# Normalised window attention, convolution, a grid of convolution cells and scaled convolution

A Trainium2 kernel in raw Bass, and a series of changes to it. Each change is traced through the code, then its result is given.

The kernel takes eight images through window attention, a first convolution, a 4 by 4 grid of convolution cells and a last scaled convolution. Each engine but Pool runs `body(m)` for m from -1 to 7, partly in a hardware loop; a body holds up to 68 conv units, and the `PE_*`, `ACT_*` and `SP_*` tables place other steps, most of them for the next images, between them. TensorE computes the units into `conv_ps`, ScalarE and VectorE empty them into the `P` and `S` buffers, and DMAs copy the halo rows that the next cells need. The first convolution and cell (0, 0) both read `S[2]`, into which VectorE writes two normalised streams per image and Pool then copies halo rows. Semaphores order everything: `c_ready` counts stream quarters, `halo[INPUT]` counts landed copies against the totals of `count_halos`, and `conv_done`, `relu_done` and `vec_relu_done` count units.

## The inputs

The reference program's inputs, by name, type and shape:

~~~text
x: float32 [8, 16, 112, 112]
L0_conv_w_qkv: float32 [48, 16]
L0_conv_w_proj: float32 [16, 16]
L0_conv_b_proj: float32 [16]
L0_conv_rel_pos_h: float32 [7, 1]
L0_conv_rel_pos_w: float32 [7, 1]
L1_conv_weight: float32 [16, 144]
L2_conv_W: float32 [4, 4, 48, 48, 3, 3]
L2_conv_b: float32 [4, 4, 48]
L3_conv_weight_int8: float32 [16, 16, 3, 3]
L3_conv_scale_weight: float32 [16]
L3_conv_bias: float32 [16]
~~~

## The kernel

This version passes the check below. Parts that the changes do not touch are left out, as marked.

~~~python
import numpy as np
import concourse.bass as bass
from concourse import mybir
from contextlib import ExitStack
FP32 = mybir.dt.float32
BF16 = mybir.dt.bfloat16
ALU = mybir.AluOpType
ACT = mybir.ActivationFunctionType
AX = mybir.AxisListType
B, CH, H, W = 8, 16, 112, 112
PW = 4
WPX = PW * PW
BLK = 8
BROWS = H // 4
XW = W // 2
BP = BLK * CH
WROWS = BROWS // PW
CHUNK = PW * XW
NWIN = XW // PW
SUBS = 2
SW = NWIN // SUBS
NSUB = WROWS * SUBS
G = H // 2
HG = G // 2
XP = W + 2
EPS = 1e-5
COLS, ROWS = 4, 4
RIGHT, UP, DOWN = 0, 1, 2
NQ = 4
QG = G // NQ
QX = W // NQ
QN = QG * QX
def cell_outs(col, row):
    if col == COLS - 1:
        return [RIGHT] if row == ROWS - 1 else [DOWN]
    return {0: [DOWN, RIGHT], ROWS - 1: [UP, RIGHT]}.get(row, [DOWN, UP, RIGHT])
def has_pair(col, row):
    return col > 0
def has_single(col, row):
    return col == 0 or 0 < row < ROWS - 1
CELLS = [(c, r) for c in range(COLS) for r in range(ROWS)]
LAST = (COLS - 1, ROWS - 1)
HALF_OF = {(0, 0): 1, (0, 1): 0, (0, 2): 1, (1, 0): 2, (1, 1): 0, (2, 0): 1, (2, 1): 0, (3, 0): 1, (3, 1): 0}
INPUT = ("input", 2)
def out_place(col, row, out):
    if out == RIGHT:
        return ("pair", row, 0)
    if out == UP:
        return ("pair", row - 1, 1)
    return ("half", HALF_OF[col, row]) if (col, row) in HALF_OF else ("pair", 3, 1)
def in_places(col, row):
    if col == 0:
        return [INPUT if row == 0 else out_place(0, row - 1, DOWN)]
    got = [("pair", row, 0), ("pair", row, 1)]
    return got + ([out_place(col, row - 1, DOWN)] if has_single(col, row) else [])
def single_place(col, row):
    return in_places(col, row)[-1]
def strips_of(col, row, u):
    return (u, u + 2) if has_single(col, row) else (2 * u, 2 * u + 1)
BODY = [((2, 2), 1), ((3, 0), 1), ((2, 3), 1), ((3, 1), 1), ((0, 0), 0), ((3, 2), 1), ((0, 1), 0), ((3, 3), 1),
        ((0, 2), 0), ((1, 0), 0), ((0, 3), 0), ((1, 1), 0), ((1, 2), 0), ((2, 0), 0), ((1, 3), 0), ((2, 1), 0)]
EARLY_BODY = [x for x in BODY if not x[1]]
LATE_BODY = [x for x in BODY if x[1]]
def units_of(body):
    return [(cell, o, u) for cell, late in body for o in cell_outs(*cell) for u in range(2)]
UNITS_F, UNITS, UNITS_L = units_of(EARLY_BODY), units_of(BODY), units_of(LATE_BODY)
NF, NB, NL = len(UNITS_F), len(UNITS), len(UNITS_L)
NS = NF + (B - 1) * NB + NL
def body_of(m):
    return (EARLY_BODY if m < 0 else LATE_BODY if m == B - 1 else BODY) if isinstance(m, int) else BODY
def units_in(m):
    return units_of(body_of(m))
def unit_base(m):
    return 0 if isinstance(m, int) and m < 0 else m * NB + NF
def n_dmas(key):
    return 2 if key[0] == "pair" else 6
def count_halos():
    n = {}
    need = {}
    def wrote(m, what, key):
        n[key] = n.get(key, 0) + n_dmas(key)
        need[m, what] = [(key, n[key])]
    for m in range(-1, B):
        if m < B - 1:
            wrote(m, "conv1", INPUT)
            wrote(m, "input", INPUT)
        for (cell, late) in body_of(m):
            need[m, cell] = [(key, n[key]) for key in in_places(*cell)]
            for o in cell_outs(*cell) if cell != LAST else []:
                wrote(m, (cell, o), out_place(*cell, o))
        if m == -1:
            n_first = dict(n)
    return need
HALOS = count_halos()
def halo_values(m, what):
    if isinstance(m, int):
        return [(key, 16 * v) for key, v in HALOS[m, what]]
    got = []
    for (key, v), (_, v1) in zip(HALOS[0, what], HALOS[1, what]):
        for j in range(B - 2):
            assert (key, v + j * (v1 - v)) in HALOS[j, what]
        got.append((key, m * (16 * (v1 - v)) + 16 * v))
    return got
PE_FIRST = {0: [("qkv", 0, 0), ("conv1", 0, 0), ("conv1", 1, 0), ("mean2", 0, 0), ("var2", 0, 0), ("qkv", 1, 0)],
# ... lines 105 to 107 left out
            41: [("mean1", 0, 0)], 42: [("var1", 0, 0), ("mean0", 0, 1)], 43: [("var0", 0, 1)],
            45: [("qkv", 0, 1)], 46: [("conv1", 0, 1)], 47: [("conv1", 1, 1)], 48: [("mean2", 0, 1)],
            49: [("var2", 0, 1)]}
PE_MID = {0: [("qkv", 1, 0)], 4: [("proj", 0, 0), ("qkv", 2, 0)], 10: [("proj", 1, 0), ("qkv", 3, 0)],
          27: [("proj", 2, 0), ("qkv", 4, 0)], 43: [("proj", 3, 0), ("qkv", 5, 0)],
          48: [("proj", 4, 0), ("qkv", 6, 0)], 52: [("proj", 5, 0)], 57: [("proj", 6, 0)], 58: [("mean1", 0, 0)],
          59: [("var1", 0, 0), ("mean0", 0, 1)], 60: [("var0", 0, 1)], 62: [("qkv", 0, 1)],
          63: [("conv1", 0, 1)], 64: [("conv1", 1, 1)], 65: [("mean2", 0, 1)], 66: [("var2", 0, 1)]}
PE_BEFORE = {0: [("qkv", 1, 0)], 4: [("proj", 0, 0), ("qkv", 2, 0)], 10: [("proj", 1, 0), ("qkv", 3, 0)],
             27: [("proj", 2, 0), ("qkv", 4, 0)], 43: [("proj", 3, 0), ("qkv", 5, 0)],
             48: [("proj", 4, 0), ("qkv", 6, 0)], 52: [("proj", 5, 0)], 57: [("proj", 6, 0)],
             58: [("mean1", 0, 0)], 59: [("var1", 0, 0)], 63: [("conv1", 0, 1), ("conv1", 1, 1)],
             64: [("mean2", 0, 1)], 65: [("var2", 0, 1)]}
ACT_FIRST = {0: [("qkv", 0, 0), ("exp", 0, 0), ("qkv", 1, 0), ("exp", 1, 0)], 3: [("exp", 2, 0)],
             5: [("qkv", 2, 0)], 6: [("exp", 3, 0)], 9: [("exp", 4, 0)], 11: [("qkv", 3, 0)],
             12: [("exp", 5, 0)], 16: [("exp", 6, 0)], 19: [("qkv", 4, 0), ("exp", 7, 0)], 23: [("exp", 8, 0)],
             26: [("qkv", 5, 0), ("exp", 9, 0)], 28: [("exp", 10, 0)], 30: [("qkv", 6, 0), ("exp", 11, 0)],
             33: [("exp", 12, 0)], 35: [("exp", 13, 0)], 45: [("qkv", 0, 1)], 46: [("exp", 0, 1)]}
ACT_MID = {0: [("qkv", 1, 0), ("exp", 1, 0)], 2: [("exp", 2, 0)], 4: [("qkv", 2, 0), ("exp", 3, 0)],
           7: [("exp", 4, 0)], 10: [("qkv", 3, 0)], 11: [("exp", 5, 0)], 19: [("exp", 6, 0)],
           26: [("qkv", 4, 0)], 27: [("exp", 7, 0)], 38: [("exp", 8, 0)], 43: [("qkv", 5, 0), ("exp", 9, 0)],
           45: [("exp", 10, 0)], 48: [("qkv", 6, 0), ("exp", 11, 0)], 50: [("exp", 12, 0)], 53: [("exp", 13, 0)],
           62: [("qkv", 0, 1)], 63: [("exp", 0, 1)]}
ACT_BEFORE = {0: [("qkv", 1, 0), ("exp", 1, 0)], 2: [("exp", 2, 0)], 4: [("qkv", 2, 0), ("exp", 3, 0)],
              7: [("exp", 4, 0)], 10: [("qkv", 3, 0)], 11: [("exp", 5, 0)], 19: [("exp", 6, 0)],
              26: [("qkv", 4, 0)], 27: [("exp", 7, 0)], 38: [("exp", 8, 0)], 43: [("qkv", 5, 0), ("exp", 9, 0)],
              45: [("exp", 10, 0)], 48: [("qkv", 6, 0), ("exp", 11, 0)], 50: [("exp", 12, 0)],
              53: [("exp", 13, 0)]}
SP_FIRST = {6: ["xb"], 40: ["xa"]}
SP_MID = {4: ["xb"], 34: ["x3"], 52: ["xa"]}
SP_BEFORE = {4: ["xb"], 34: ["x3"]}
SP_LATE = {34: ["x3"]}
SP_LAST = {NL - 4: ["last"]}
SHARED_MID, SHARED_LATE, SHARED_LAST = [(0, 0), (0, 1), (0, 2), (0, 3)], [(0, 0), (0, 1), (0, 2), (0, 3)], []
def shared_in(m):
    return {-1: [], B - 2: SHARED_LATE, B - 1: SHARED_LAST}.get(m, SHARED_MID) if isinstance(m, int) else SHARED_MID
def n_shared(m, end):
    return sum(cell in shared_in(m) for cell, _, _ in units_in(m)[:end])
def vec_value(m, k):
    per = sum(cell in SHARED_MID for cell, _, _ in UNITS)
    if not isinstance(m, int):
        return m * per + n_shared(m, k + 1)
    return max(min(m, B - 2), 0) * per + (n_shared(B - 2, NB) if m == B - 1 else 0) + n_shared(m, k + 1)
def sides(m, first, mid, before, late={}, last={}):
    return {-1: first, B - 3: before, B - 2: late, B - 1: last}.get(m, mid) if isinstance(m, int) else mid
W_PAIR, W_SINGLE, _n = {}, {}, 0
for _c in CELLS:
    for _o in cell_outs(*_c):
        for _has, _at in ((has_pair, W_PAIR), (has_single, W_SINGLE)):
            if _has(*_c):
                _at[_c, _o] = _n
                _n += 3 * 32
W_ALL = _n
def conv_block(nc, x, wqkv, wproj, bproj, rel_bias, w1, wc, bc, w3, sw3, b3, g_all, ident, out):
    ctx = ExitStack()
    with ctx:
        def sb(name, shape, dt=FP32):
            return ctx.enter_context(nc.sbuf_tensor(name, shape, dt))
        def sem(name):
            return ctx.enter_context(nc.semaphore(name))
        x3_dram = nc.dram_tensor("x3_scratch", [B, 128, QG * W], FP32, kind="Internal").ap()
        prm_dram = nc.dram_tensor("prm_scratch", [2, B * 2 * CH], FP32, kind="Internal").ap()
        amax_dram = nc.dram_tensor("amax_scratch", [128], FP32, kind="Internal").ap()
        P = [sb(f"pair{r}", [128, G, XP]) for r in range(ROWS)]
        S = [sb(f"half{k}", [128, HG, XP]) for k in range(3)]
# ... lines 173 to 183 left out
        XA = sb("x_block", [BP, BROWS * XW])
        XB = sb("stream0", [128, QG, W])
        QKV = sb("qkv", [BP, 2, 3, CHUNK])
        E = sb("scores", [BP, 2, SW, WPX * WPX])
# ... lines 188 to 209 left out
        conv_ps = ctx.enter_context(nc.psum_tensor("conv_banks", [128, 4, 512], FP32))
        side_ps = ctx.enter_context(nc.psum_tensor("side_banks", [128, 3, 512], FP32))
        stat_ps = ctx.enter_context(nc.psum_tensor("stat_bank", [128, 512], FP32))
        relw = E[:, 0, 0, :]
        def stat(k):
            return stat_ps[:, CHUNK + 16 * k:CHUNK + 16 * (k + 1)]
        proj_ps = stat_ps[:, 0:CHUNK]
        E_LEN = SW * WPX * WPX
# ... lines 218 to 221 left out
        def row_max(m):
            return m[:].unsqueeze(2).to_broadcast([BP, SW * WPX, WPX])
        def first_sum(kind, j):
            return conv_ps[0:BP, 2 * (kind == "num") + j % 2, 0:SW * WPX]
        flat = [t[:].rearrange("p g x -> p (g x)") for t in (*P, *S)]
        XF = [flat[t][:, 0:G * W] for t in range(2)]
        VF = flat[2]
        Q = [flat[3].bitcast(BF16)[:, t * G * XP:(t + 1) * G * XP].rearrange("p (g x) -> p g x", g=G)
             for t in range(2)]
        QH = [flat[4 + t].bitcast(BF16).rearrange("p (g x) -> p g x", g=G) for t in range(2)]
# ... lines 232 to 240 left out
        w_in = sem("w_in")
        conv_done = sem("conv_done")
        relu_done = sem("relu_done")
        vec_relu_done = sem("vec_relu_done")
        added = sem("added")
        finished = sem("finished")
        conv1_done = sem("conv1_done")
        added1 = sem("added1")
        moved = sem("moved")
        side_chain = sem("side_chain")
        conv1_chain = sem("conv1_chain")
        main_chain = sem("main_chain")
        held = sem("held")
        sp_held = sem("sp_held")
        pe_held = sem("pe_held")
        pool_held = sem("pool_held")
        norm_sems = [{n: sem(f"{n}{k}") for n in ("meanvar_ready", "mean_done", "spread_ready",
                                                  "var_done", "base_ready", "rstd_done", "norm_ready")}
                     for k in range(4)]
        xn_ready = sem("xn_ready")
        qkv_done = sem("qkv_done")
        qkv_ready = sem("qkv_ready")
        scores_ready = sem("scores_ready")
        exp_done = sem("exp_done")
        att_ready = sem("att_ready")
        first_chain = sem("first_chain")
        first_max_ready = sem("first_max_ready")
        first_den_done = sem("first_den_done")
        first_weighted = sem("first_weighted")
        first_num_done = sem("first_num_done")
        proj_done = sem("proj_done")
        x1_ready = sem("x1_ready")
        c_ready = sem("c_ready")
        x3_stored = sem("x3_stored")
        halo = {("pair", r, g): sem(f"halo_{r}_{g}") for r in range(ROWS) for g in range(2)}
        halo[INPUT] = sem("halo_input")
        halo |= {("half", k): sem(f"halo_half{k}") for k in range(3)}
        amax_ready = sem("amax_ready")
        prm_out = sem("prm_out")
        prm_in = sem("prm_in")
        amax_in = sem("amax_in")
        xf_in = [sem(f"xf_in{t}") for t in range(2)]
        w3_in = sem("w3_in")
        w3_ready = sem("w3_ready")
        q_zeroed = sem("q_zeroed")
        last_chain = sem("last_chain")
        scales_ready = sem("scales_ready")
        v_ready = sem("v_ready")
        q_ready = sem("q_ready")
        q_halo = [[sem(f"q_halo{t}{h}") for h in range(2)] for t in range(2)]
        conv3_done = sem("conv3_done")
        scaled = sem("scaled")
        summed = sem("summed")
        out_stored = sem("out_stored")
        def wait_halos(eng, m, what, kinds=("pair", "half", "input")):
            for key, value in halo_values(m, what):
                if key[0] in kinds:
                    eng.wait_ge(halo[key], value)
        def unit_banks(k):
            return 2 * (k % 2)
        def unit_operands(k, cell, o, u, quarters):
            n = unit_banks(k)
            bias = 3 * CELLS.index(cell) + o
            key = out_place(*cell, o)
            far = has_single(*cell)
            for q in quarters:
                at = slice(32 * q, 32 * q + 32)
                cols = slice(1 + QX * q, 1 + QX * (q + 1))
                b_ap = b_cell[at, bias:bias + 1]
                if key[0] == "half" and far:
                    for h in range(2):
                        yield (S[key[1]][64 * h:64 * h + 32, QG * u:QG * (u + 1), cols],
                               conv_ps[at, n + h, 0:QN].rearrange("p (g j) -> p g j", j=QX), b_ap)
                    continue
                if key[0] == "half":
                    dst = S[key[1]][64 * u:64 * u + 32, :, cols].rearrange("p (b g) j -> p b g j", b=2)
                else:
                    own = P[key[1]][32 * key[2]:32 * key[2] + 32, :, cols]
                    if far:
                        dst = own.rearrange("p (b g) j -> p b g j", b=2)[:, :, QG * u:QG * (u + 1), :]
                    else:
                        dst = own[:, HG * u:HG * (u + 1), :].rearrange("p (b g) j -> p b g j", b=2)
                yield dst, conv_ps[at, n:n + 2, 0:QN].rearrange("p b (g j) -> p b g j", j=QX), b_ap
        def send_half(eng, key):
            T, s = S[key[1]], halo[key]
            for at in (0, 64):
                eng.dma_start(T[at + 32:at + 48, 1:HG], T[at + 16:at + 32, 0:HG - 1]).then_inc(s, 16)
                eng.dma_start(T[at + 48:at + 64, 0:HG - 1], T[at:at + 16, 1:HG]).then_inc(s, 16)
            eng.dma_start(T[96:112, 0], T[16:32, HG - 1]).then_inc(s, 16)
            eng.dma_start(T[48:64, HG - 1], T[64:80, 0]).then_inc(s, 16)
        block = ctx.enter_context(nc.Block())
        @block.sync
        def _(sp):
            def load_x(i):
                if not (isinstance(i, int) and i == 0):
                    sp.wait_ge(xn_ready, i * WROWS)
                for h in range(2):
                    for g in range(NQ):
                        at = 64 * h + 16 * g
                        sp.dma_start(XA[at:at + 16].rearrange("p (y w) -> p y w", w=XW),
                                     x[i][:, BROWS * g:BROWS * (g + 1), XW * h:XW * (h + 1)]).then_inc(x_in, 16)
            def load_xb(i):
                if not (isinstance(i, int) and i == 0):
                    sp.wait_ge(added1, i * NQ)
                for q in range(NQ):
                    for r in range(2):
                        at = 32 * q + 16 * r
                        sp.dma_start(XB[at:at + 16], x[i].rearrange("c (q g r) w -> q r c g w", q=NQ, r=2)[q, r]
                                     ).then_inc(xb_in, 16)
            def send_pair(key):
                T, own, s = P[key[1]], 32 * key[2], halo[key]
                at = 64 + own
                sp.dma_start(T[at:at + 16, 1:G], T[own + 16:own + 32, 0:G - 1]).then_inc(s, 16)
                sp.dma_start(T[at + 16:at + 32, 0:G - 1], T[own:own + 16, 1:G]).then_inc(s, 16)
            def side_step(m, kind):
                if kind == "xb":
                    load_xb(m + 2)
                elif kind == "xa":
                    load_x(m + 3)
                elif kind == "x3":
                    store_x3(m)
                elif kind == "last":
                    sp.wait_ge(conv_done, NS - 4)
                    sp.sem_inc(sp_held, 1)
                    sp.wait_ge(x3_stored, (B - 1) * 16)
                    load_last(0, 0, 4)
                    load_last(1, 4, B - 1)
            def store_x3(i):
                sp.wait_ge(finished, i + 1)
                sp.dma_start(x3_dram[i], X2[:].rearrange("p g w -> p (g w)")).then_inc(x3_stored, 16)
            def load_last(t, first, end):
                for i in range(first, end):
                    o = 32 * (i % 4)
                    sp.dma_start(XF[t][o:o + 32].rearrange("p (q n) -> p q n", q=NQ),
                                 x3_dram[i].rearrange("(q p) n -> p q n", q=NQ)).then_inc(xf_in[t], 16)
            def body(m):
                for k, (cell, o, u) in enumerate(units_in(m)):
                    for kind in sides(m, SP_FIRST, SP_MID, SP_BEFORE, SP_LATE, SP_LAST).get(k, []):
                        side_step(m, kind)
                    if u == 1 and cell != LAST:
                        sp.wait_ge(relu_done, unit_base(m) + k + 1)
                        if cell in shared_in(m):
                            sp.sem_inc(sp_held, 1)
                            sp.wait_ge(vec_relu_done, vec_value(m, k))
                        key = out_place(*cell, o)
                        send_half(sp, key) if key[0] == "half" else send_pair(key)
            load_x(0)
            for dst, src in ((ga[:], g_all), (wq_sb[:], wqkv), (relb[:], rel_bias[0].partition_broadcast(BP)),
                             (relw, rel_bias[1].partition_broadcast(BP)), (wp_sb[:], wproj),
                             (bp_sb[:], bproj), (w_c1[:], w1), (b_cell[:], bc),
                             (swF[:, 0:1], sw3), (swF[:, 1:2], b3), (eye, ident)):
                sp.dma_start(dst, src).then_inc(consts_in, 16)
            sp.dma_start(w_all[:], wc).then_inc(w_in, 16)
            load_xb(0)
            load_x(1)
            sp.wait_ge(zeroed, N_ZERO)
            body(-1)
            with sp.Fori(0, B - 3) as m:
                body(m)
            body(B - 3)
            body(B - 2)
            body(B - 1)
            sp.wait_ge(conv_done, NS)
            sp.dma_start(w3f, w3).then_inc(w3_in, 16)
            store_x3(B - 1)
            sp.wait_ge(x3_stored, B * 16)
            load_last(1, B - 1, B)
            sp.wait_ge(amax_ready, 1)
            for k in range(2):
                sp.dma_start(prm_dram[k].rearrange("(p b) -> p b", p=32), nm3[0:32, 2 + k, :]).then_inc(prm_out, 16)
            sp.dma_start(amax_dram.rearrange("(p b) -> p b", p=128), amx[:]).then_inc(prm_out, 16)
            sp.wait_ge(prm_out, 48)
# ... lines 413 to 418 left out
            for t in range(2):
                for h in range(2):
                    sp.wait_ge(q_ready, t * NQ + (HG // 14 + 1 if h == 0 else NQ))
                    lo, hi = h * HG, (h + 1) * HG
                    top, bot = max(lo, 1), min(hi, G - 1)
                    for o in range(0, 128, 32):
                        sp.dma_start(QH[t][o:o + 16, top:hi, :], Q[t][o + 16:o + 32, top - 1:hi - 1, :]
# ... lines 426 to 440 left out
        def _(pool):
            pool.memset(minus_half[:], -0.5).then_inc(half_set, 1)
            pool.wait_ge(half_set, 1)
            def clear(ap, counted, n):
                if n:
                    pool.wait_ge(counted, n)
                pool.memset(ap, 0.0).then_inc(counted, 1)
                return n + 1
            def rstd(i, k, nm, n):
                p = nm.shape[0]
                s = norm_sems[k]
                pool.wait_ge(s["base_ready"], i + 1)
                nc.gpsimd.tensor_tensor(nm[:, 2], nm[:, 1], minus_half[0:p, 0:n],
                                        ALU.pow).then_inc(s["rstd_done"], 1)
            def rstd_of(i, k):
                rstd(i, k, (nm0, nm1, nm2)[k][:].rearrange("p (k n) -> p k n", n=1), 1)
            rstd_of(0, 0)
            n = 0
            for T in (P[0], P[2], P[3], *S, P[1]):
                rows = T.shape[1]
                if T is P[1]:
                    pool.wait_ge(first_num_done, NSUB)
                n = clear(T[:, :, 0:XP:XP - 1], zeroed, n)
                for at, g in (((32, 0), (96, rows - 1)) if rows == HG else
                              ((64, 0), (96, 0), (64, rows - 1), (96, rows - 1))):
                    n = clear(T[at:at + 32, g, 1:XP - 1], zeroed, n)
            pool.wait_ge(zeroed, n)
            assert n == N_ZERO
            def send_input(i, which):
                pool.wait_ge(c_ready, i * 2 * NQ + (which + 1) * NQ)
                pool.sem_inc(pool_held, 1)
                send_half(pool, INPUT)
            rstd_of(0, 1)
            send_input(0, 0)
            rstd_of(1, 0)
            with pool.Fori(0, B - 2) as b:
                rstd_of(b, 2)
                send_input(b, 1)
                rstd_of(b + 1, 1)
                send_input(b + 1, 0)
                rstd_of(b + 2, 0)
            rstd_of(B - 2, 2)
            send_input(B - 2, 1)
            rstd_of(B - 1, 1)
            send_input(B - 1, 0)
            rstd_of(B - 1, 2)
            send_input(B - 1, 1)
            pool.wait_ge(added, B)
            n = 0
            for t in range(2):
                for T in (Q[t], QH[t]):
                    n = clear(T[:, :, 0:XP:XP - 1], q_zeroed, n)
                for g in (0, G - 1):
                    n = clear(QH[t][:, g, 1:XP - 1], q_zeroed, n)
            pool.wait_ge(q_zeroed, n)
            rstd(0, 3, nm3[:], B)
        @block.scalar
        def _(act):
            def side_step(m, kind, k):
                i = m + 2
                if kind == "qkv":
                    act.wait_ge(qkv_done, i * WROWS + k + 1)
                    if isinstance(m, int) and m == -2:
                        act.wait_ge(first_weighted, SUBS * max(k - 1, 0))
                    else:
                        act.wait_ge(att_ready, i * NSUB + SUBS * max(k - 1, 0))
                    nc.scalar.activation(QKV[:, k % 2], side_ps[0:BP, :, 0:CHUNK], ACT.Copy
                                         ).then_inc(qkv_ready, 1)
                else:
                    act.wait_ge(scores_ready, i * NSUB + k + 1)
                    e = first_E[k % 4] if isinstance(m, int) and m == -2 else E[:, k % 2]
                    nc.scalar.activation(e, e, ACT.Exp).then_inc(exp_done, 1)
# ... lines 513 to 526 left out
            def body(m):
                for k, (cell, o, u) in enumerate(units_in(m)):
                    for kind, j, d in sides(m, ACT_FIRST, ACT_MID, ACT_BEFORE).get(k, []):
                        side_step(m + d, kind, j)
                    empty(m, k, cell, o, u)
# ... lines 532 to 558 left out
        def _(pe):
            def mean_step(i, k, mv, gmat, p, n=1):
                s = norm_sems[k]
                pe.wait_ge(s["meanvar_ready"], i + 1)
                nc.tensor.matmul(stat(k)[0:p, 0:n], gmat, mv[:, 0:n], start=True, stop=True).then_inc(s["mean_done"], 1)
            def var_step(i, k, mv, gmat, p, n=1):
                s = norm_sems[k]
                pe.wait_ge(s["spread_ready"], i + 1)
                nc.tensor.matmul(stat(k)[0:p, 0:2 * n], gmat, mv[:, 0:2 * n], start=True, stop=True
                                 ).then_inc(s["var_done"], 1)
            def conv1(i, attending, half):
                if half == 0:
                    wait_halos(pe, i - 1, "conv1")
                    pe.wait_ge(qkv_ready, (i + 1) * WROWS + attending)
                else:
                    pe.wait_ge(added1, i * NQ + 1)
                pe.sem_inc(pe_held, 1)
                a, b = 2 * half, 2 * half + 1
                for xs in ((a, b), (b, a)):
                    for kx in range(3):
                        for s in range(NQ):
                            at = slice(64 * (s // 2), 64 * (s // 2) + 64)
                            xq = xs[s // 2]
                            rhs = S[INPUT[1]][at, QG * (s % 2):QG * (s % 2 + 1), QX * xq + kx:QX * (xq + 1) + kx]
                            done = nc.tensor.matmul(side_ps[32 * s:32 * s + 32, xq % 3, 0:QN],
                                                    w_c1[at, 32 * kx:32 * kx + 32], rhs, start=kx == 0, stop=kx == 2)
                done.then_inc(conv1_done, 1)
            def side_step(m, kind, k):
                i = m + 2
                if kind == "mean0":
                    if not (isinstance(i, int) and i == 0):
                        pe.wait_ge(norm_sems[1]["spread_ready"], i)
                        pe.sem_inc(pe_held, 1)
                    mean_step(i, 0, mv0, ga[:], BP)
                elif kind == "var0":
                    if not (isinstance(i, int) and i == 0):
                        pe.wait_ge(norm_sems[1]["base_ready"], i)
                        pe.sem_inc(pe_held, 1)
                    var_step(i, 0, mv0, ga[:], BP)
                elif kind == "mean1":
                    mean_step(i, 1, mv1, ga[:], BP)
                elif kind == "var1":
                    var_step(i, 1, mv1, ga[:], 128)
                elif kind == "mean2":
                    mean_step(m + 1, 2, mv2, ga[:], 128)
                elif kind == "var2":
                    var_step(m + 1, 2, mv2, ga[:], 128)
                elif kind == "conv1":
                    conv1(m + 1, 0 if isinstance(m, int) and m == B - 2 else 1, k)
                elif kind == "qkv":
                    pe.wait_ge(xn_ready, i * WROWS + k + 1)
                    pe.wait_ge(qkv_ready, i * WROWS + k)
                    if k and not (isinstance(m, int) and m == -2):
                        pe.wait_ge(added1, (m + 2) * NQ)
                    rhs = att[:, k % 3, :].rearrange("p (i w j) -> p w i j", i=PW, j=PW)
                    for o in range(3):
                        done = nc.tensor.matmul(side_ps[0:BP, o, 0:CHUNK], wq_sb[:, o, :], rhs, start=True, stop=True)
                    done.then_inc(qkv_done, 1)
                else:
                    pe.wait_ge(att_ready, i * NSUB + SUBS * (k + 1))
                    if not (isinstance(i, int) and i == 0 and k == 0):
                        pe.wait_ge(x1_ready, i * WROWS + k)
                    rhs = att[:, k % 3].rearrange("p (w g r j) -> p r g w j", g=2, r=2, j=PW)
                    for h in range(2):
                        dst = proj_ps.rearrange("p (g x) -> p g x", g=2)[:, :, XW * h:XW * (h + 1)]
                        for r in range(2):
                            done = nc.tensor.matmul(dst, wp_sb[:, h, r], rhs[:, r], start=r == 0, stop=r == 1)
                    done.then_inc(proj_done, 1)
            def conv_unit(m, k, cell, o, u, first):
                row = cell[1]
                n = unit_banks(k)
                if first:
                    wait_halos(pe, m, cell, ("pair",))
                if not (isinstance(m, int) and m < 0 and k < 2):
                    pe.wait_ge(relu_done, unit_base(m) + k - 1)
# ... lines 634 to 654 left out
                if single and first:
                    wait_halos(pe, m, cell, ("half",))
                if single and (first or not has_pair(*cell)):
                    pe.sem_inc(pe_held, 1)
                T = S[single_place(*cell)[1]] if single else None
                for kx in range(3) if single else []:
# ... lines 661 to 668 left out
            def body(m):
                seen = None
                for k, (cell, o, u) in enumerate(units_in(m)):
                    for kind, j, d in sides(m, PE_FIRST, PE_MID, PE_BEFORE).get(k, []):
                        side_step(m + d, kind, j)
                    if cell == (0, 0) and cell != seen:
                        wait_halos(pe, m, "input")
                    conv_unit(m, k, cell, o, u, cell != seen).then_inc(conv_done, 1)
                    seen = cell
            pe.wait_ge(consts_in, N_CONST * 16)
            def first_sums(kind, j, done_sem):
                e = first_E[j % 4].rearrange("p w (a b) -> p (w a) b", b=WPX)
                for b in range(WPX):
                    done = nc.tensor.matmul(first_sum(kind, j), eye, e[:, :, b], start=b == 0, stop=b == WPX - 1)
                done.then_inc(done_sem, 1)
# ... lines 684 to 686 left out
            def first_den(j):
                pe.wait_ge(exp_done, j + 1)
                if j >= 2:
                    pe.wait_ge(att_ready, j - 1)
                first_sums("den", j, first_den_done)
# ... lines 692 to 735 left out
        def _(dve):
            class Chain:
                def __init__(self, s, per_image):
                    self.s, self.per, self.n, self.i = s, per_image, 0, 0
                def start(self, i):
                    self.i, self.n = i, 0
                def inc(self, ins):
                    self.n += 1
                    return ins.then_inc(self.s, 1)
                def wait(self):
                    dve.wait_ge(self.s, self.i * self.per + self.n)
                def hold(self):
                    self.wait()
                    dve.sem_inc(held, 1)
                def end(self):
                    assert self.n == self.per, self.n
            side = Chain(side_chain, SIDE_CHAIN)
            second = Chain(conv1_chain, CONV1_CHAIN)
# ... lines 754 to 756 left out
            def centre(i, k, ch, mv, dev, n=1):
                s = norm_sems[k]
                p = mv.shape[0]
                dve.wait_ge(s["mean_done"], i + 1)
                ch.inc(nc.vector.tensor_tensor(dev, mv[:, 0:n], stat(k)[0:p, 0:n], ALU.subtract))
                ch.wait()
                ch.inc(nc.vector.tensor_tensor(dev, dev, dev, ALU.mult))
                ch.wait()
                nc.vector.tensor_tensor(mv[:, n:2 * n], mv[:, n:2 * n], dev, ALU.add).then_inc(s["spread_ready"], 1)
# ... lines 766 to 776 left out
            def norm(i, k, ch, mv, dev, nm, n=1):
                centre(i, k, ch, mv, dev, n)
                spread(i, k, ch, nm, n)
            def block_stats(k, rows, st, mv, ch):
                for c in range(NQ):
                    ch.inc(nc.vector.bn_stats(st[:, c, :], rows[:, c * QN:(c + 1) * QN]))
                ch.hold()
                nc.vector.bn_aggr(mv[:], st[:].rearrange("p c k -> p (c k)")).then_inc(norm_sems[k]["meanvar_ready"], 1)
            def normalise_chunk(i, k):
                if k == 0:
                    dve.wait_ge(norm_sems[0]["norm_ready"], i + 1)
                    dve.sem_inc(held, 1)
                dve.wait_ge(proj_done, i * WROWS + max(k - 2, 0))
                nc.vector.tensor_scalar(att[:, k % 3], XA[:, k * CHUNK:(k + 1) * CHUNK], nm0[:, 2:3], nm0[:, 3:4],
                                        ALU.mult, ALU.add).then_inc(xn_ready, 1)
            def normalise_stream(n, nm, i, last_read=None):
                X = (XB, X1)[n - 1]
                dve.wait_ge(norm_sems[n]["norm_ready"], i + 1)
                if n == 1 and last_read is not None:
                    dve.sem_inc(held, 1)
                    dve.wait_ge(conv_done, last_read)
                for q in range(NQ):
                    at = slice(32 * q, 32 * q + 32)
                    h, lo = q // 2, QG * (q % 2)
                    nc.vector.tensor_scalar(S[INPUT[1]][64 * h:64 * h + 32, lo:lo + QG, 1:W + 1], X[at], nm[at, 2:3],
                                            nm[at, 3:4], ALU.mult, ALU.add).then_inc(c_ready, 1)
            def empty(m, cells):
                for k, (cell, o, u) in enumerate(units_in(m)):
                    if cell not in cells:
                        continue
                    dve.wait_ge(conv_done, unit_base(m) + k + 1)
                    for dst, src, b_ap in unit_operands(k, cell, o, u, range(2, NQ)):
                        done = nc.vector.tensor_scalar(dst, src, b_ap, 0.0, ALU.add, ALU.max)
                    done.then_inc(vec_relu_done, 1)
            def products(i, j, ch, e):
# ... lines 812 to 816 left out
                q = QKV[:, k % 2, 0, lo:hi].rearrange("p (w a) -> p w a", a=WPX).unsqueeze(3).to_broadcast(shape)
                key = QKV[:, k % 2, 1, lo:hi].rearrange("p (w a) -> p w a", a=WPX).unsqueeze(2).to_broadcast(shape)
                e4 = e.rearrange("p w (a b) -> p w a b", a=WPX)
                ch.inc(nc.vector.tensor_tensor(e4, q, key, ALU.mult))
                ch.wait()
                ch.inc(nc.vector.tensor_tensor(e, e, relb[:].unsqueeze(1).to_broadcast([BP, SW, WPX * WPX]), ALU.add))
                ch.wait()
            def scores(i, j, ch, e, m):
                ea = e.rearrange("p w (a b) -> p (w a) b", a=WPX)
                products(i, j, ch, e)
                dve.wait_ge(scores_ready, i * NSUB + j)
                ch.inc(nc.vector.tensor_reduce(m[:], ea, AX.X, ALU.max))
                ch.wait()
                nc.vector.tensor_tensor(ea, ea, row_max(m), ALU.subtract).then_inc(scores_ready, 1)
# ... lines 831 to 847 left out
            def residual(i, k):
                dve.wait_ge(proj_done, i * WROWS + k + 1)
                if k == 0:
                    dve.sem_inc(held, 1)
                    dve.wait_ge(xb_in, (i + 1) * N_LOAD * 16)
                rows = XB[:].rearrange("p g w -> p (g w)")[:, k * CHUNK:(k + 1) * CHUNK]
                nc.vector.scalar_tensor_tensor(rows, proj_ps, bp_sb[:, 0:1], rows, ALU.add, ALU.add
                                               ).then_inc(x1_ready, 1)
            def stream_stats(ch, X, st):
                rows = X[:].rearrange("p g w -> p (g w)")
                for c in range(NQ):
                    ch.inc(nc.vector.bn_stats(st[:, c, :], rows[:, c * QN:(c + 1) * QN]))
            def first_weigh(j):
                k, s = divmod(j, SUBS)
                lo, hi = s * SW * WPX, (s + 1) * SW * WPX
                e4 = first_E[j % 4].rearrange("p w (a b) -> p w a b", a=WPX)
                v = QKV[:, k % 2, 2, lo:hi].rearrange("p (w a) -> p w a", a=WPX).unsqueeze(2).to_broadcast([BP, SW, WPX, WPX])
                dve.wait_ge(first_den_done, j + 1)
                nc.vector.tensor_tensor(e4, e4, v, ALU.mult).then_inc(first_weighted, 1)
            def first_divide(j):
                k, s = divmod(j, SUBS)
                lo, hi = s * SW * WPX, (s + 1) * SW * WPX
                if j:
                    dve.wait_ge(att_ready, j)
                first.inc(nc.vector.reciprocal(den[:], first_sum("den", j)))
                dve.wait_ge(first_num_done, j + 1)
                first.wait()
                nc.vector.tensor_tensor(att[:, k % 3, lo:hi], first_sum("num", j), den[:], ALU.mult).then_inc(att_ready, 1)
# ... lines 876 to 926 left out
            def finish(m, i):
# ... lines 928 to 935 left out
                main_.inc(nc.vector.tensor_reduce(cur3[:, 2:3], rows, AX.X, ALU.max))
                nc.vector.tensor_reduce(cur3[:, 3:4], rows, AX.X, ALU.min).then_inc(finished, 1)
                main_.hold()
                main_.inc(nc.vector.bn_aggr(cur3[:, 0:2], st3[:].rearrange("p c k -> p (c k)")))
# ... lines 940 to 943 left out
            def move_stream(i):
                if not (isinstance(i, int) and i == 0):
                    dve.wait_ge(x3_stored, i * 16)
                nc.vector.tensor_copy(X2[:], X1[:]).then_inc(moved, 1)
            def body(m):
                early, late = isinstance(m, int) and m < 0, isinstance(m, int) and m >= B - 2
                if late:
                    if m < B - 1:
                        add_conv1(m + 1)
                        empty(m, SHARED_LATE[:-1])
                        finish(m, m)
                        empty(m, SHARED_LATE[-1:])
                        move_stream(m + 1)
                    else:
                        empty(m, SHARED_LAST)
                        finish(m, m)
                    return
                i = m + 2
                side.start(i - 1)
                scores(i, 0, side, E[:, 0], mx)
                add_conv1(m + 1)
                for j in range(NSUB):
                    if j % SUBS == 0 and j // SUBS + 1 < WROWS:
                        normalise_chunk(i, j // SUBS + 1)
                    if j + 1 < NSUB:
                        scores(i, j + 1, side, E[:, (j + 1) % 2], mx)
                    weigh(i, j)
                    if not early:
                        if 4 <= j < 8:
                            empty(m, SHARED_MID[j - 4:j - 3])
                        if j == 6:
                            finish(m, m)
                    if j == 9:
                        move_stream(m + 1)
                    if j > SUBS and j % SUBS == 1:
                        residual(i, j // SUBS - 1)
                last_read = unit_base(m) + 1 + units_in(m).index(((1, 1), RIGHT, 1))
                more = not (isinstance(m, int) and m == B - 3)
                turn(i, side, last_read, more)
                if more:
                    side.end()
# ... lines 985 to 1009 left out
            last.wait()
            nc.vector.tensor_reduce(amx[:], ext[:, 0, :], AX.X, ALU.max).then_inc(amax_ready, 1)
            dve.wait_ge(w3_in, 16)
            dve.wait_ge(conv_done, NS)
# ... lines 1014 to 1040 left out
N_CONST = 11
N_LOAD = 2 * NQ
N_ZERO = 5 * ROWS + 3 * 3
N_QZERO = 8
ROUND = 1.5 * 2.0 ** 23
SIDE_CHAIN = 2 * (NQ + 3) + NSUB * 7
CONV1_CHAIN = NQ + 3
MAIN_CHAIN = NQ + 3
# ... lines 1049 to 1059 left out
def _arrays(a):
# ... lines 1061 to 1082 left out
    bc = np.tile(a["L2_conv_b"].reshape(len(CELLS) * 3, CH).T, (8, 1))
# ... lines 1084 to 1096 left out
    g_all = np.tile(same, (BLK, BLK)) / (2 * BLK)
    return {
        "x": x, "wqkv": wqkv, "wproj": wproj, "bproj": np.tile(a["L0_conv_b_proj"], BLK)[:, None],
        "rel_bias": rel, "w1": w1s, "wc": wc, "bc": bc, "w3": w3.reshape(128, -1),
        "sw3": np.tile(a["L3_conv_scale_weight"], 8)[:, None], "b3": np.tile(a["L3_conv_bias"], 8)[:, None],
# ... lines 1102 to 1104 left out
def kernel(**inputs):
# ... lines 1106 to 1111 left out
    args = [nc.dram_tensor(n, v.shape, mybir.dt.from_np(v.dtype), kind="ExternalInput").ap()
            for n, v in arrays.items()]
    args.append(nc.dram_tensor("out_dram", (B, CH, H, W), FP32, kind="ExternalOutput").ap())
# ... lines 1115 to 1118 left out
~~~

## The check

Each version is built for the chip and then run in the instruction-level simulator with its race detector on. The run must end, and the outputs must be finite and agree with the reference within bounds. A version can fail by a data race (a PSUM bank conflict among them), a semaphore race, a deadlock, NaN or inf, wrong values, a read of memory that it has not written, or a refusal by the build. The simulator fills memory that was never written with NaN and refuses most reads of bytes that still belong to an earlier tile.

## Change 1, to the kernel above

~~~diff
--- before.py
+++ after.py
@@ -292,7 +292,7 @@
         scaled = sem("scaled")
         summed = sem("summed")
         out_stored = sem("out_stored")
-        def wait_halos(eng, m, what, kinds=("pair", "half", "input")):
+        def wait_halos(eng, m, what, kinds=("pair", "half")):
             for key, value in halo_values(m, what):
                 if key[0] in kinds:
                     eng.wait_ge(halo[key], value)
~~~

The default `kinds` of `wait_halos` loses "input", so calls that pass no `kinds` no longer wait on `halo[INPUT]`. Two things are to be checked: whether the matmuls of `conv1` read `S[INPUT[1]]` only after the first stream's `send_half` copies have landed, and whether the matmuls of cell (0, 0) read it only after the second stream's copies have landed.

`conv1` with `half == 0` calls `wait_halos(pe, i - 1, "conv1")` and passes no `kinds`. For image 0 the table holds the pair (`INPUT`, 6), a wait for 96. The key's kind is "input", so `if key[0] in kinds` now drops it. What is left is `pe.wait_ge(qkv_ready, (i + 1) * WROWS + attending)`, a count of 8 from ScalarE's copies into `QKV`, which wait on `qkv_done` and on `first_weighted` or `att_ready`.

Pool meanwhile waits for `c_ready` 4 and posts six copies. The first writes `T[32:48, 1:HG]` of `S[2]`. The first matmul, with `s` and `kx` 0, reads `S[2][0:64, 0:14, 0:28]`, which holds partitions 32 to 47. No wait joins the two, so the read races with that copy.

For cell (0, 0), `wait_halos(pe, m, "input")` is emptied the same way, and the calls printed in `conv_unit` pass ("pair",) and ("half",). The wait for 192 is gone too, a second fault. `PE_FIRST[0]` puts `conv1` ahead of unit 0, so the race in `conv1` is met first.

Verdict: it fails with a data race.

Result: the version failed with a data race.

~~~text
RaceCondition: Single-core race (core 0)
READ(half2) without proper synchronization with prior op WRITE(half2) that updates halo_input to 16, but this READ only waited on halo_input >= 0. The prior op is SDMA packets on SWDGE queue 0 (qPoolDynamic) engines 0,1,2,3,4,5,6,7,8,9,10,11,12,13,14,15 (#0 on engine 0).
Prior Instruction I-1088 :  PL DMACopy out=[dt.float32@half2_set+102258:[[3192, 16], [1, 3078]]] in=[dt.float32@half2_set+51072:[[3192, 16], [1, 3078]]] queue=qPoolDynamic mode=Copy oob_is_err=True cce_op=AluOpType.bypass single_packet=False ant_dge_precooked=False  update:S[halo_input]+=16
[cut]
~~~

## Change 2, to the kernel above

~~~diff
--- before.py
+++ after.py
@@ -133,10 +133,10 @@
               26: [("qkv", 4, 0)], 27: [("exp", 7, 0)], 38: [("exp", 8, 0)], 43: [("qkv", 5, 0), ("exp", 9, 0)],
               45: [("exp", 10, 0)], 48: [("qkv", 6, 0), ("exp", 11, 0)], 50: [("exp", 12, 0)],
               53: [("exp", 13, 0)]}
-SP_FIRST = {6: ["xb"], 40: ["xa"]}
-SP_MID = {4: ["xb"], 34: ["x3"], 52: ["xa"]}
-SP_BEFORE = {4: ["xb"], 34: ["x3"]}
-SP_LATE = {34: ["x3"]}
+SP_FIRST = {0: ["input"], 6: ["xb"], 40: ["xa"], 44: ["conv1"]}
+SP_MID = {0: ["input"], 4: ["xb"], 34: ["x3"], 52: ["xa"], 60: ["conv1"]}
+SP_BEFORE = {0: ["input"], 4: ["xb"], 34: ["x3"], 60: ["conv1"]}
+SP_LATE = {0: ["input"], 34: ["x3"]}
 SP_LAST = {NL - 4: ["last"]}
 SHARED_MID, SHARED_LATE, SHARED_LAST = [(0, 0), (0, 1), (0, 2), (0, 3)], [(0, 0), (0, 1), (0, 2), (0, 3)], []
 def shared_in(m):
@@ -253,7 +253,6 @@
         held = sem("held")
         sp_held = sem("sp_held")
         pe_held = sem("pe_held")
-        pool_held = sem("pool_held")
         norm_sems = [{n: sem(f"{n}{k}") for n in ("meanvar_ready", "mean_done", "spread_ready",
                                                   "var_done", "base_ready", "rstd_done", "norm_ready")}
                      for k in range(4)]
@@ -352,6 +351,9 @@
                 at = 64 + own
                 sp.dma_start(T[at:at + 16, 1:G], T[own + 16:own + 32, 0:G - 1]).then_inc(s, 16)
                 sp.dma_start(T[at + 16:at + 32, 0:G - 1], T[own:own + 16, 1:G]).then_inc(s, 16)
+            def send_input(i, which):
+                sp.wait_ge(c_ready, i * 2 * NQ + (which + 1) * NQ)
+                send_half(sp, INPUT)
             def side_step(m, kind):
                 if kind == "xb":
                     load_xb(m + 2)
@@ -359,6 +361,10 @@
                     load_x(m + 3)
                 elif kind == "x3":
                     store_x3(m)
+                elif kind == "conv1":
+                    send_input(m + 2, 0)
+                elif kind == "input":
+                    send_input(m + 1, 1)
                 elif kind == "last":
                     sp.wait_ge(conv_done, NS - 4)
                     sp.sem_inc(sp_held, 1)
@@ -394,6 +400,7 @@
             load_xb(0)
             load_x(1)
             sp.wait_ge(zeroed, N_ZERO)
+            send_input(0, 0)
             body(-1)
             with sp.Fori(0, B - 3) as m:
                 body(m)
@@ -466,25 +473,15 @@
                     n = clear(T[at:at + 32, g, 1:XP - 1], zeroed, n)
             pool.wait_ge(zeroed, n)
             assert n == N_ZERO
-            def send_input(i, which):
-                pool.wait_ge(c_ready, i * 2 * NQ + (which + 1) * NQ)
-                pool.sem_inc(pool_held, 1)
-                send_half(pool, INPUT)
             rstd_of(0, 1)
-            send_input(0, 0)
             rstd_of(1, 0)
             with pool.Fori(0, B - 2) as b:
                 rstd_of(b, 2)
-                send_input(b, 1)
                 rstd_of(b + 1, 1)
-                send_input(b + 1, 0)
                 rstd_of(b + 2, 0)
             rstd_of(B - 2, 2)
-            send_input(B - 2, 1)
             rstd_of(B - 1, 1)
-            send_input(B - 1, 0)
             rstd_of(B - 1, 2)
-            send_input(B - 1, 1)
             pool.wait_ge(added, B)
             n = 0
             for t in range(2):
~~~

The `send_input` calls move from the Pool queue to the SP queue, at new steps in the `SP_*` tables and before `body(-1)`, and `pool_held` goes. Two things are to be checked: whether every `c_ready` wait on SP can be met without any DMA that SP issues later, and whether the sends on `halo[INPUT]` keep the order and count that `count_halos` assumes.

SP waits for `c_ready` 4, posts `send_input(0, 0)`, and at `k = 0` waits for 8. The second four need `var2` of image 0, which follows `conv1` in `PE_FIRST[0]`; `conv1` needs `halo[INPUT]` 96, already posted, and all of that list precedes the wait for 192. SP's next DMA, at `k = 1`, was already behind `relu_done` 2 and so behind cell (0, 0) and `c_ready` 8.

Step "conv1" at 44 or 60 follows SP's `relu_done` wait for every unit through 43 or 59. That is past `last_read` (30, or 48 above the base) and past `mean1` and `var1`; the loads of `x` stand earlier too. A later "input" step at 0 follows all units of the previous body, whose PE list held that image's `conv1`, `mean2` and `var2`. Only VectorE and Pool's `rstd_of` remain.

The sends run (0,0), (0,1), (1,0), then (m+1,1), (m+2,0) through m = 5, then (7,1). These are 16 sends of six copies, 96 counts each, in the "conv1", "input" order of `count_halos`.

Verdict: it passes the check.

Result: the version passed the check.

## Change 3, to the kernel above

~~~diff
--- before.py
+++ after.py
@@ -73,7 +73,7 @@
 def unit_base(m):
     return 0 if isinstance(m, int) and m < 0 else m * NB + NF
 def n_dmas(key):
-    return 2 if key[0] == "pair" else 6
+    return 6 if key[0] == "half" else 2
 def count_halos():
     n = {}
     need = {}
~~~

The function `n_dmas` now returns 6 for "half" keys alone and 2 for all others, `INPUT` included. Two things are to be checked: whether the count for `INPUT` equals the number of DMAs that `send_half` posts on `halo[INPUT]`, and whether the values PE waits for before `conv1` and cell (0, 0) are reached only once all of that stream's copies have landed.

`send_half` posts four copies in `for at in (0, 64)` and two after it, each with `.then_inc(s, 16)`: six copies, 96 counts per stream. `INPUT` is ("input", 2), whose kind is not "half", so `n_dmas` now gives 2. `count_halos` books 2 and 4 for m = -1, and PE waits for 32 and 64 where the posted totals are 96 and 192.

`conv1` of image 0 therefore passes at 32. Pool posts all six copies behind one `c_ready` wait, with no wait between them. The Trainium skill's page on DMA says that a copy's engines finish independently and that an intermediate count does not tell which bytes have landed. So 32 can be made up by the first two copies or by the last two, and the wait stands for no definite copy: a semaphore race. The matmuls with `s` 2 and 3 also read partitions 64 to 127, of which 96 to 127 are filled by the third, fourth and fifth copies.

The wait for 64 before cell (0, 0) is already covered by the first stream's 96, a second fault. It stands after `conv1` on PE's queue, so the wait for 32 is met first.

Verdict: it fails with a semaphore race.

Result: the version failed with a semaphore race.

~~~text
SemaphoreRace: PE (I-3641) waits for semaphore $173 halo_input >= 32, which can be met by Pool (I-1088) (incremented it to 16), Pool (I-1089) (incremented it to 32) and also by Pool (I-1092) (incremented it to 80), Pool (I-1093) (incremented it to 96): on hardware the wait may pass after either.
~~~
